# Layer norm of the user rows rebuilt on 32-wide slices: whole-group statistics through a spreading matmul, Vector-engine block transposes, and new loads, buffers and semaphores

A Trainium2 kernel in raw Bass, reviewed for correctness before it was run.

## The reference

~~~python
import numpy as np
import jax
import jax.numpy as jnp
def _softmax(x, axis=-1):
    return jax.nn.softmax(x, axis=axis)
def _gelu(x):
    return jax.nn.gelu(x, approximate=True)
def _silu(x):
    return jax.nn.silu(x)
def _sigmoid(x):
    return jax.nn.sigmoid(x)
def _layernorm(x, axis=-1, eps=1e-05):
    m = jnp.mean(x, axis=axis, keepdims=True)
    v = jnp.var(x, axis=axis, keepdims=True)
    return (x - m) / jnp.sqrt(v + eps)
def _scatter_add(tgt, idx, src, axis=0):
    return tgt.at[idx].add(src)
def _segment_sum(src, seg, n):
    return jax.ops.segment_sum(src, seg, n)
kernel_name = 'mk_adj_preln_d1_adj_r2_bb32ed'
def setup_inputs(seed: int=0):
    np.random.seed(seed)
    _w = jnp.asarray
    def _rec_inputs():
        import jax
        import jax.numpy as jnp
        _gk = jax.random.key(seed)
        x = -8.776e-05 + 1 * jax.random.normal(jax.random.fold_in(_gk, 1), (10000, 128), jnp.float32)
        _a = jax.random.bernoulli(jax.random.fold_in(_gk, 2), 0.0016, (10000, 10000))
        _a = jnp.logical_or(_a, jnp.eye(10000, dtype=bool))
        _af = _a.astype(jnp.float32)
        _af = _af * jax.random.uniform(jax.random.fold_in(_gk, 3), (10000, 10000), jnp.float32, 0.05, 1)
        adj = _af
        return (x, adj)
    x, adj = _rec_inputs()
    def _L0_gnn_setup():
        import jax, jax.numpy as jnp
        import numpy as np
        N_USER = 10000
        N_ITEM = 10000
        HID = 128
        key = jax.random.key(seed)
        k1, k2, k3, k4, k5, k6, k7 = jax.random.split(key, 7)
        scale = 1.0 / np.sqrt(HID)
        return {'user_feat': jax.random.normal(k1, (N_USER, HID), dtype=jnp.float32), 'item_feat': jax.random.normal(k2, (N_ITEM, HID), dtype=jnp.float32), 'adj': jax.random.uniform(k3, (N_USER, N_ITEM), dtype=jnp.float32), 'W_item': jax.random.uniform(k4, (HID, HID), dtype=jnp.float32, minval=-scale, maxval=scale), 'b_item': jax.random.uniform(k5, (HID,), dtype=jnp.float32, minval=-scale, maxval=scale), 'W_user': jax.random.uniform(k6, (HID, HID), dtype=jnp.float32, minval=-scale, maxval=scale), 'b_user': jax.random.uniform(k7, (HID,), dtype=jnp.float32, minval=-scale, maxval=scale)}
    _L0_gnn_all = _L0_gnn_setup()
    _L0_gnn_in = {k: v for k, v in _L0_gnn_all.items() if k in ('item_feat', 'W_item', 'b_item', 'W_user', 'b_user')}
    del _L0_gnn_all
    return {'x': x, 'adj': adj, 'L0_gnn_item_feat': _L0_gnn_in['item_feat'], 'L0_gnn_W_item': _L0_gnn_in['W_item'], 'L0_gnn_b_item': _L0_gnn_in['b_item'], 'L0_gnn_W_user': _L0_gnn_in['W_user'], 'L0_gnn_b_user': _L0_gnn_in['b_user']}
def reference(x, adj, L0_gnn_item_feat, L0_gnn_W_item, L0_gnn_b_item, L0_gnn_W_user, L0_gnn_b_user):
    import jax
    import jax.numpy as jnp
    def _L0_gnn_ref(user_feat, item_feat, adj, W_item, b_item, W_user, b_user):
        import jax, jax.numpy as jnp
        import numpy as np
        N_USER = 10000
        N_ITEM = 10000
        HID = 128
        h = item_feat @ W_item.T + b_item
        b = user_feat @ W_user.T + b_user
        return jax.nn.relu(adj @ h + b)
    h = jnp.maximum(_layernorm(x, axis=-1), 0.0)
    x = x + _L0_gnn_ref(h, L0_gnn_item_feat, adj, L0_gnn_W_item, L0_gnn_b_item, L0_gnn_W_user, L0_gnn_b_user)
    return x
_drawn_inputs = setup_inputs
def setup_inputs(seed=0):
    import zlib
    import numpy as np
    out = dict(_drawn_inputs(seed))
    spreads = {}
    factors = {}
    for name, (base, spread) in spreads.items():
        noise = np.random.default_rng([zlib.crc32(name.encode()), seed]).standard_normal(out[name].shape)
        drawn = base * np.exp(spread * noise) if base else spread * noise
        out[name] = jnp.asarray(drawn.astype(out[name].dtype))
    for name, factor in factors.items():
        out[name] = (out[name] * factor).astype(out[name].dtype)
    return out
~~~

## The kernel before

This version passed the check below.

~~~python
from contextlib import ExitStack
import concourse.bass as bass
from concourse import mybir
P = 128
N_USER = 10000
N_ITEM = 10000
HID = 128
EPS = 1e-5
ACC_BANKS = 4
BANK_PITCH = 512
SLOT_W = ACC_BANKS * BANK_PITCH
BANK_W = 512
GROUP_W = ACC_BANKS * BANK_W
GROUPS = -(-N_USER // GROUP_W)
LAST_BANK_W = N_USER - (GROUPS * ACC_BANKS - 1) * BANK_W
ROW_TILES = 4
ROW_T = BANK_W // ROW_TILES
LAST_ROW_T = LAST_BANK_W // ROW_TILES
RING_GAP = 96
CHUNKS = N_ITEM // P
REM = N_ITEM - CHUNKS * P
A_SLOTS = 6
S_SLOTS = 3
LOADS = CHUNKS // A_SLOTS
SPLITS = CHUNKS // S_SLOTS
ROWS_BLOCK = 32
REM_AFTER = 2
TRIO = 3
TRIOS = CHUNKS // TRIO
TRIO_W = TRIO * P
H_BANKS = 2
LEAD = 2
ITEM_SLOTS = 2
PIECE_TRIOS = A_SLOTS // TRIO
PIECES = TRIOS // PIECE_TRIOS
PIECE_W = PIECE_TRIOS * TRIO_W
UNITS = ACC_BANKS
BODY = 12
H_REM_AT = 3 * BODY
REM_AT = H_REM_AT + 4
FREE = 1
SPLIT_TILES = 3
PARTS = ACC_BANKS - 1
WARM_FIRST = 8
WARM_THEN = 6
assert 0 < LAST_BANK_W <= BANK_W and LAST_BANK_W % ROW_TILES == 0 and BANK_W <= BANK_PITCH
assert CHUNKS % S_SLOTS == 0 and CHUNKS % A_SLOTS == 0 and CHUNKS % TRIO == 0 and A_SLOTS % TRIO == 0
assert PIECES * PIECE_TRIOS == TRIOS and PIECES == LOADS
assert REM < ROWS_BLOCK and ACC_BANKS * ROWS_BLOCK <= P
F32 = mybir.dt.float32
F32R = mybir.dt.float32r
ALU = mybir.AluOpType
ACT = mybir.ActivationFunctionType
AX_X = mybir.AxisListType.X
CENTRE_AT = 4
SQUARE_AT = 7
VAR_AT = 8
X_AT = 9
SQRT_AT = 11
NORM_AT = 12
TRANSPOSE_AT = 14
COPY_AT = 17
USER_AT = 18
AHEAD = 2
def unit_at(c, at):
    k, rest = divmod(c - at, BODY)
    return k if rest == 0 and 0 <= k < UNITS else None
def bank_w(g, k):
    return LAST_BANK_W if g == GROUPS - 1 and k == ACC_BANKS - 1 else BANK_W
def row_t(g, k):
    return bank_w(g, k) // ROW_TILES
def group_w(g):
    return sum(bank_w(g, k) for k in range(ACC_BANKS))
def graph_layer(nc, adj_tiles, adj_rem, ones_row, item_t, x_rows, x_t, w_item_t, b_item_rows, w_user_t, b_user, out_t):
    with ExitStack() as ctx:
        def sb(name, shape, dt=F32):
            return ctx.enter_context(nc.sbuf_tensor(name, shape, dt))
        def sem(name):
            return ctx.enter_context(nc.semaphore(name))
        wi = sb("wi", [P, HID])
        wu = sb("wu", [P, HID])
        bi = sb("bi", [P, HID])
        sb("gap", [P, RING_GAP])
        hi_ring = sb("hi_ring", [P, S_SLOTS, SLOT_W], F32R)
        lo_ring = sb("lo_ring", [P, S_SLOTS, SLOT_W], F32R)
        h_hi = sb("h_hi", [P, CHUNKS, HID], F32R)
        h_lo = sb("h_lo", [P, CHUNKS, HID], F32R)
        a_ring = sb("a_ring", [P, A_SLOTS, SLOT_W])
        a_rem = sb("a_rem", [P, BANK_W])
        h_rem = sb("h_rem", [P, HID])
        items = sb("items", [P, ITEM_SLOTS, PIECE_W])
        items_rem = sb("items_rem", [P, REM])
        h_full = sb("h_full", [P, H_BANKS, TRIO, HID])
        h_full_rem = sb("h_full_rem", [REM, HID])
        ident = sb("ident", [ROW_T, ROW_T])
        y = sb("y", [P, ACC_BANKS, BANK_W])
        rows = sb("rows", [ROW_T, ROW_TILES, HID])
        centred = sb("centred", [ROW_T, ROW_TILES, HID])
        squares = sb("squares", [ROW_T, ROW_TILES, HID])
        normed = sb("normed", [ROW_T, ROW_TILES, HID])
        normed_t = sb("normed_t", [P, BANK_W])
        stat = sb("stat", [ROW_T, 8, ROW_TILES])
        banks = [[ctx.enter_context(nc.psum_tensor(f"acc{half}{k}", [P, 512], F32)) for k in range(ACC_BANKS)] for half in range(2)]
        h_banks, h_rem_bank, warm_bank = banks[1][2:4], banks[1][1], banks[1][0]
        def acc_of(g):
            return banks[g % 2]
        def turned_of(g):
            return banks[(g + 1) % 2][0]
        bias_loaded = sem("bias_loaded")
        w_item_loaded = sem("w_item_loaded")
        user_loaded = sem("user_loaded")
        item_loaded = [sem(f"item_loaded{i}") for i in range(ITEM_SLOTS)]
        item_first_loaded = sem("item_first_loaded")
        item_rem_loaded = sem("item_rem_loaded")
        a_loaded = [sem(f"a_loaded{s}") for s in range(A_SLOTS)]
        part_loaded = [sem(f"part_loaded{k}") for k in range(PARTS)]
        part_hi = sem("part_hi")
        part_lo = sem("part_lo")
        rem_loaded = sem("rem_loaded")
        ones_loaded = sem("ones_loaded")
        rows_loaded = sem("rows_loaded")
        ident_zero = sem("ident_zero")
        ident_set = sem("ident_set")
        h_done = sem("h_done")
        h_summed = sem("h_summed")
        h_hi_set = sem("h_hi_set")
        h_lo_set = sem("h_lo_set")
        h_rem_done = sem("h_rem_done")
        h_rem_summed = sem("h_rem_summed")
        rem_set = sem("rem_set")
        hi_written = sem("hi_written")
        lo_written = [sem(f"lo_written{s}") for s in range(A_SLOTS)]
        chunk_used = [sem(f"chunk_used{s}") for s in range(S_SLOTS)]
        acc_done = sem("acc_done")
        y_ready = [sem(f"y_ready{k}") for k in range(ACC_BANKS)]
        stored = sem("stored")
        last_stored = sem("last_stored")
        rem_used = sem("rem_used")
        chain = sem("chain")
        centred_ready = sem("centred_ready")
        squares_ready = sem("squares_ready")
        var_ready = sem("var_ready")
        half_set = sem("half_set")
        rstd_set = sem("rstd_set")
        std_ready = sem("std_ready")
        normed_ready = sem("normed_ready")
        turned_ready = sem("turned_ready")
        normed_t_ready = sem("normed_t_ready")
        x_loaded = sem("x_loaded")
        block = ctx.enter_context(nc.Block())
        @block.sync
        def _(sp):
            def load_piece(piece):
                slot = piece % ITEM_SLOTS
                if piece >= ITEM_SLOTS:
                    sp.wait_ge(h_done, PIECE_TRIOS * (piece - ITEM_SLOTS + 1))
                sp.dma_start(items[:, slot, :], item_t[:, piece * PIECE_W:(piece + 1) * PIECE_W]).then_inc(item_loaded[slot], 16)
            def load_tile(g, c):
                s, turn = c % A_SLOTS, g * LOADS + c // A_SLOTS
                if turn > 0:
                    sp.wait_ge(lo_written[s], turn)
                sp.dma_start(a_ring[:, s, 0:group_w(g)], adj_tiles[g * CHUNKS + c, :, 0:group_w(g)]).then_inc(a_loaded[s], 16)
            def load_rem(g):
                if g > 0:
                    sp.wait_ge(rem_used, g)
                for k in range(ACC_BANKS):
                    row = k * ROWS_BLOCK
                    sp.dma_start(a_rem[row:row + REM, 0:bank_w(g, k)], adj_rem[g * ACC_BANKS + k, :, 0:bank_w(g, k)]).then_inc(rem_loaded, 16)
            def store(k):
                sp.wait_ge(y_ready[k], GROUPS)
                sp.dma_start(out_t[GROUPS - 1, :, k, 0:bank_w(GROUPS - 1, k)], y[:, k, 0:bank_w(GROUPS - 1, k)]).then_inc(last_stored, 16)
            sp.dma_start(items[:, 0, 0:TRIO_W], item_t[:, 0:TRIO_W]).then_inc(item_first_loaded, 16)
            for k in range(ACC_BANKS):
                cols = slice(k * BANK_W, (k + 1) * BANK_W)
                landed = part_loaded[k] if k < PARTS else a_loaded[0]
                sp.dma_start(a_ring[:, 0, cols], adj_tiles[0, :, cols]).then_inc(landed, 16)
            sp.dma_start(items[:, 0, TRIO_W:PIECE_W], item_t[:, TRIO_W:PIECE_W]).then_inc(item_loaded[0], 16)
            load_tile(0, 1)
            load_tile(0, 2)
            load_piece(1)
            for c in range(3, A_SLOTS):
                load_tile(0, c)
            sp.dma_start(items_rem[:, :], item_t[:, CHUNKS * P:N_ITEM]).then_inc(item_rem_loaded, 16)
            sp.dma_start(wu[:, :], w_user_t).then_inc(user_loaded, 16)
            for k in range(ACC_BANKS):
                row = k * ROWS_BLOCK + REM
                sp.dma_start(h_rem[row:row + 1, :], b_user).then_inc(user_loaded, 16)
                sp.dma_start(a_rem[row:row + 1, :], ones_row).then_inc(ones_loaded, 16)
            for g in range(GROUPS):
                for turn in range(LOADS):
                    if turn == REM_AFTER:
                        load_rem(g)
                    if g == 0 and 1 <= turn < PIECES - 1:
                        load_piece(turn + 1)
                    for s in range(A_SLOTS):
                        if g > 0 or turn > 0:
                            load_tile(g, turn * A_SLOTS + s)
            for k in range(ACC_BANKS):
                store(k)
            sp.wait_ge(last_stored, 16 * ACC_BANKS)
        @block.gpsimd
        def _(pool):
            nc.gpsimd.memset(ident[:, :], 0.0).then_inc(ident_zero, 1)
            pool.wait_ge(ident_zero, 1)
            nc.gpsimd.affine_select(out=ident[:, :], in_=ident[:, :], compare_op=ALU.not_equal, fill=1.0, base=0,
                                    pattern=[[-1, ROW_T]], channel_multiplier=1).then_inc(ident_set, 1)
            def load_rows(g, k):
                u = g * UNITS + k
                pool.dma_start(rows[0:row_t(g, k), :, :], x_rows[u, 0:row_t(g, k), :, :]).then_inc(rows_loaded, 16)
            def load_x(g, k):
                pool.dma_start(y[:, k, 0:bank_w(g, k)], x_t[g, :, k, 0:bank_w(g, k)]).then_inc(x_loaded, 16)
            pool.wait_ge(hi_written, 2)
            load_rows(0, 0)
            for g in range(GROUPS):
                if g > 0:
                    for k in range(ACC_BANKS):
                        pool.wait_ge(y_ready[k], g)
                        pool.dma_start(out_t[g - 1, :, k, :], y[:, k, :]).then_inc(stored, 16)
                    pool.wait_ge(stored, g * (16 * ACC_BANKS))
                for k in range(UNITS):
                    if (g, k) != (GROUPS - 1, UNITS - 1):
                        pool.wait_ge(centred_ready, g * UNITS + k + 1)
                        load_rows(*divmod(g * UNITS + k + 1, UNITS))
                    pool.wait_ge(hi_written, g * CHUNKS + X_AT + k * BODY)
                    load_x(g, k)
        @block.scalar
        def _(act):
            act.dma_start(wi[:, :], w_item_t).then_inc(w_item_loaded, 16)
            act.dma_start(bi[:, :], b_item_rows).then_inc(bias_loaded, 16)
            def tile_there(g, c):
                act.wait_ge(a_loaded[c % A_SLOTS], (g * LOADS + c // A_SLOTS + 1) * 16)
            def slot_free(g, c):
                uses = g * SPLITS + c // S_SLOTS
                if uses > 0:
                    act.wait_ge(chunk_used[c % S_SLOTS], uses)
            def round_hi(g, c):
                s, r = c % A_SLOTS, c % S_SLOTS
                tile_there(g, c)
                slot_free(g, c)
                nc.scalar.copy(hi_ring[:, r, 0:group_w(g)], a_ring[:, s, 0:group_w(g)]).then_inc(hi_written, 1)
            def round_part(c, k):
                s, r = c % A_SLOTS, c % S_SLOTS
                if c == 0 and k < PARTS:
                    act.wait_ge(part_loaded[k], 16)
                else:
                    tile_there(0, c)
                cols = slice(k * BANK_W, (k + 1) * BANK_W)
                nc.scalar.copy(hi_ring[:, r, cols], a_ring[:, s, cols]).then_inc(part_hi if k < PARTS else hi_written, 1)
            def h_round_hi(trio):
                act.wait_ge(h_summed, trio + 1)
                nc.scalar.copy(h_hi[:, trio * TRIO:(trio + 1) * TRIO, :], h_full[:, trio % H_BANKS, :, :]).then_inc(h_hi_set, 1)
            def h_rem_round():
                act.wait_ge(h_rem_summed, 1)
                for k in range(ACC_BANKS):
                    row = k * ROWS_BLOCK
                    nc.scalar.copy(h_rem[row:row + REM, :], h_full_rem[:, :]).then_inc(rem_set, 1)
            def square(g, k):
                n = row_t(g, k)
                act.wait_ge(centred_ready, g * UNITS + k + 1)
                nc.scalar.activation(squares[0:n, :, :], centred[0:n, :, :], ACT.Square).then_inc(squares_ready, 1)
            def root_of_var(g, k):
                n = row_t(g, k)
                act.wait_ge(var_ready, g * UNITS + k + 1)
                nc.scalar.activation(stat[0:n, 4, :], stat[0:n, 3, :], ACT.Sqrt).then_inc(std_ready, 1)
            def copy_turned(g, k):
                act.wait_ge(turned_ready, g * UNITS + k + 1)
                nc.scalar.copy(normed_t[:, 0:bank_w(g, k)], turned_of(g)[:, 0:bank_w(g, k)]).then_inc(normed_t_ready, 1)
            for g in range(GROUPS):
                for c in range(CHUNKS):
                    if g == 0 and c < SPLIT_TILES:
                        for part in range(ACC_BANKS):
                            round_part(c, part)
                            if c == 0 and part == 0:
                                h_round_hi(0)
                    else:
                        round_hi(g, c)
                    if g == 0 and c in (1, 4):
                        h_round_hi(1 if c == 1 else 2)
                    if g == 0 and c % TRIO == 0 and c >= 2 * TRIO and c // TRIO + 1 < TRIOS:
                        h_round_hi(c // TRIO + 1)
                    if g == 0 and c == REM_AT:
                        h_rem_round()
                    for at, step in ((SQUARE_AT, square), (SQRT_AT, root_of_var), (COPY_AT, copy_turned)):
                        k = unit_at(c, at)
                        if k is not None:
                            step(g, k)
        @block.vector
        def _(dve):
            def subtract_lo(g, c):
                s, r = c % A_SLOTS, c % S_SLOTS
                dve.wait_ge(hi_written, g * CHUNKS + c + 1)
                n = group_w(g)
                nc.vector.tensor_tensor(lo_ring[:, r, 0:n], a_ring[:, s, 0:n], hi_ring[:, r, 0:n], ALU.subtract).then_inc(lo_written[s], 1)
            def subtract_part(c, k):
                s, r = c % A_SLOTS, c % S_SLOTS
                if k < PARTS:
                    dve.wait_ge(part_hi, c * PARTS + k + 1)
                else:
                    dve.wait_ge(hi_written, c + 1)
                cols = slice(k * BANK_W, (k + 1) * BANK_W)
                nc.vector.tensor_tensor(lo_ring[:, r, cols], a_ring[:, s, cols], hi_ring[:, r, cols],
                                        ALU.subtract).then_inc(part_lo if k < PARTS else lo_written[s], 1)
            def h_add_bias(trio):
                dve.wait_ge(h_done, trio + 1)
                nc.vector.tensor_tensor(h_full[:, trio % H_BANKS, :, :],
                                        h_banks[trio % H_BANKS][:, 0:TRIO_W].rearrange("p (c d) -> p c d", d=HID),
                                        bi[:, :].unsqueeze(1).broadcast_to([P, TRIO, HID]), ALU.add).then_inc(h_summed, 1)
            def h_subtract_lo(trio):
                dve.wait_ge(h_hi_set, trio + 1)
                nc.vector.tensor_tensor(h_lo[:, trio * TRIO:(trio + 1) * TRIO, :], h_full[:, trio % H_BANKS, :, :],
                                        h_hi[:, trio * TRIO:(trio + 1) * TRIO, :], ALU.subtract).then_inc(h_lo_set, 1)
            def h_rem_add_bias():
                dve.wait_ge(h_rem_done, 1)
                nc.vector.tensor_tensor(h_full_rem[:, :], h_rem_bank[0:REM, 0:HID], bi[0:REM, :], ALU.add).then_inc(h_rem_summed, 1)
            steps = 6
            def stats(g, k):
                n = row_t(g, k)
                return n, [n, ROW_TILES, HID], [stat[0:n, i, :] for i in range(8)]
            def centre(g, k):
                u = g * UNITS + k
                n, wide, (total, mean, *_) = stats(g, k)
                dve.wait_ge(rows_loaded, u * 16 + 16)
                nc.vector.reduce_sum(total, rows[0:n, :, :], AX_X).then_inc(chain, 1)
                dve.wait_ge(chain, u * steps + 1)
                nc.vector.tensor_scalar(mean, total, 1.0 / HID, None, ALU.mult).then_inc(chain, 1)
                dve.wait_ge(chain, u * steps + 2)
                nc.vector.tensor_tensor(centred[0:n, :, :], rows[0:n, :, :], mean.unsqueeze(2).broadcast_to(wide),
                                        ALU.subtract).then_inc(centred_ready, 1)
            def variance(g, k):
                u = g * UNITS + k
                n, wide, (total, mean, total_sq, var, *_) = stats(g, k)
                dve.wait_ge(squares_ready, u + 1)
                nc.vector.reduce_sum(total_sq, squares[0:n, :, :], AX_X).then_inc(chain, 1)
                dve.wait_ge(chain, u * steps + 3)
                nc.vector.tensor_scalar(var, total_sq, 1.0 / HID, EPS, ALU.mult, ALU.add).then_inc(var_ready, 1)
            def norm(g, k):
                u = g * UNITS + k
                n, wide, (total, mean, total_sq, var, std, inv, root, rstd) = stats(g, k)
                dve.wait_ge(std_ready, u + 1)
                nc.vector.reciprocal(inv, std).then_inc(chain, 1)
                dve.wait_ge(chain, u * steps + 4)
                nc.vector.tensor_tensor(root, inv, var, ALU.mult).then_inc(chain, 1)
                dve.wait_ge(chain, u * steps + 5)
                nc.vector.tensor_tensor(inv, root, std, ALU.add).then_inc(chain, 1)
                dve.wait_ge(chain, u * steps + 6)
                nc.vector.tensor_scalar(root, inv, 0.5, None, ALU.mult).then_inc(half_set, 1)
                dve.wait_ge(half_set, u + 1)
                nc.vector.reciprocal(rstd, root).then_inc(rstd_set, 1)
                dve.wait_ge(rstd_set, u + 1)
                nc.vector.scalar_tensor_tensor(out=normed[0:n, :, :], in0=centred[0:n, :, :], scalar=0.0,
                                               in1=rstd.unsqueeze(2).broadcast_to(wide), op0=ALU.max,
                                               op1=ALU.mult).then_inc(normed_ready, 1)
            def empty(g, k):
                cols = y[:, k, 0:bank_w(g, k)]
                dve.wait_ge(x_loaded, 16 * ACC_BANKS * (g + 1))
                if k < PARTS:
                    dve.wait_ge(acc_done, g * PARTS + k + 1)
                else:
                    dve.wait_ge(chunk_used[(CHUNKS - 1) % S_SLOTS], (g + 1) * SPLITS)
                nc.vector.scalar_tensor_tensor(out=cols, in0=acc_of(g)[k][:, 0:bank_w(g, k)], scalar=0.0, in1=cols,
                                               op0=ALU.max, op1=ALU.add).then_inc(y_ready[k], 1)
            dve.wait_ge(bias_loaded, 16)
            h_add_bias(0)
            for g in range(GROUPS):
                for c in range(CHUNKS):
                    if g == 0 and c < SPLIT_TILES:
                        for part in range(ACC_BANKS):
                            subtract_part(c, part)
                            if c == 0 and part == 0:
                                h_subtract_lo(0)
                    else:
                        subtract_lo(g, c)
                    if g == 0:
                        if c == 0:
                            h_add_bias(1)
                        if c == 1:
                            h_subtract_lo(1)
                        if c == 3:
                            h_add_bias(2)
                        if c == 4:
                            h_subtract_lo(2)
                            h_add_bias(3)
                        if c % TRIO == 0 and c >= 2 * TRIO and c // TRIO + 1 < TRIOS:
                            h_subtract_lo(c // TRIO + 1)
                        if c % TRIO == 1 and c >= 2 * TRIO and c // TRIO + LEAD < TRIOS:
                            h_add_bias(c // TRIO + LEAD)
                        if c == H_REM_AT + 1:
                            h_rem_add_bias()
                    elif c == AHEAD - 1:
                        empty(g - 1, 0)
                        empty(g - 1, 1)
                    elif c == AHEAD:
                        empty(g - 1, 2)
                        empty(g - 1, 3)
                    for at, step in ((CENTRE_AT, centre), (VAR_AT, variance), (NORM_AT, norm)):
                        k = unit_at(c, at)
                        if k is not None:
                            step(g, k)
            for k in range(ACC_BANKS):
                empty(GROUPS - 1, k)
        @block.tensor
        def _(pe):
            def warm(times):
                for _ in range(times):
                    nc.tensor.matmul(warm_bank[0:ROW_T, 0:ROW_T], ident[:, :], ident[:, :], start=True, stop=True, skip_group_check=True)
            def h_trio(trio):
                piece, part = divmod(trio, PIECE_TRIOS)
                slot, bank = piece % ITEM_SLOTS, h_banks[trio % H_BANKS]
                if trio == 0:
                    pe.wait_ge(item_first_loaded, 16)
                else:
                    pe.wait_ge(item_loaded[slot], 16 * (piece // ITEM_SLOTS + 1))
                if trio >= H_BANKS:
                    pe.wait_ge(h_summed, trio - H_BANKS + 1)
                for m in range(TRIO):
                    at = part * TRIO_W + m * P
                    last = nc.tensor.matmul(bank[:, m * HID:(m + 1) * HID], items[:, slot, at:at + P], wi[:, :],
                                            start=(m == 0), stop=True, skip_group_check=True)
                last.then_inc(h_done, 1)
            def h_rem_product():
                pe.wait_ge(item_rem_loaded, 16)
                nc.tensor.matmul(h_rem_bank[0:REM, 0:HID], items_rem[:, :], wi[:, :],
                                 start=True, stop=True, skip_group_check=True).then_inc(h_rem_done, 1)
            def turn_normed(g, k):
                turned, n = turned_of(g), row_t(g, k)
                if g > 0 and k == 0:
                    pe.wait_ge(y_ready[0], g)
                pe.wait_ge(normed_ready, g * UNITS + k + 1)
                for t in range(ROW_TILES):
                    last = nc.tensor.transpose(turned[:, t * n:(t + 1) * n], normed[0:n, t, :], ident[0:n, 0:n])
                last.then_inc(turned_ready, 1)
            def user_product(g, k):
                if (g, k) == (0, 0):
                    pe.wait_ge(user_loaded, 16 + 16 * ACC_BANKS)
                pe.wait_ge(normed_t_ready, g * UNITS + k + 1)
                nc.tensor.matmul(acc_of(g)[k][:, 0:bank_w(g, k)], wu[:, :], normed_t[:, 0:bank_w(g, k)], start=False, stop=False,
                                 skip_group_check=True)
            def left_over(g):
                if g == 0:
                    pe.wait_ge(rem_set, ACC_BANKS)
                    pe.wait_ge(ones_loaded, 16 * ACC_BANKS)
                pe.wait_ge(rem_loaded, (g + 1) * (16 * ACC_BANKS))
                for k in range(ACC_BANKS):
                    rows_k = slice(k * ROWS_BLOCK, k * ROWS_BLOCK + REM + 1)
                    last = nc.tensor.matmul(acc_of(g)[k][:, 0:bank_w(g, k)], h_rem[rows_k, :], a_rem[rows_k, 0:bank_w(g, k)],
                                            start=False, stop=False, skip_group_check=True)
                last.then_inc(rem_used, 1)
            def tile(g, c):
                s, r, acc = c % A_SLOTS, c % S_SLOTS, acc_of(g)
                split = g == 0 and c < SPLIT_TILES
                for k in range(ACC_BANKS):
                    if split and k < PARTS:
                        pe.wait_ge(part_hi, c * PARTS + k + 1)
                    elif split or k == 0:
                        pe.wait_ge(hi_written, g * CHUNKS + c + 1)
                    if c == 0 and g > 1:
                        pe.wait_ge(y_ready[k], g - 1)
                    cols = slice(k * BANK_W, k * BANK_W + bank_w(g, k))
                    hi, lo = hi_ring[:, r, cols], lo_ring[:, r, cols]
                    nc.tensor.matmul(acc[k][:, 0:bank_w(g, k)], h_lo[:, c, :], hi, start=(c == 0), stop=False, skip_group_check=True)
                    nc.tensor.matmul(acc[k][:, 0:bank_w(g, k)], h_hi[:, c, :], hi, start=False, stop=False, skip_group_check=True)
                    if split and k < PARTS:
                        pe.wait_ge(part_lo, c * PARTS + k + 1)
                    elif split or k == 0:
                        pe.wait_ge(lo_written[s], g * LOADS + c // A_SLOTS + 1)
                    last = nc.tensor.matmul(acc[k][:, 0:bank_w(g, k)], h_hi[:, c, :], lo, start=False, stop=(c == CHUNKS - 1),
                                            skip_group_check=True)
                    if k == PARTS:
                        last.then_inc(chunk_used[r], 1)
                    elif c == CHUNKS - 1:
                        last.then_inc(acc_done, 1)
            pe.wait_ge(ident_set, 1)
            warm(WARM_FIRST)
            pe.wait_ge(w_item_loaded, 16)
            h_trio(0)
            warm(WARM_THEN)
            for g in range(GROUPS):
                if g > 0:
                    pe.wait_ge(normed_t_ready, g * UNITS)
                if g == 1:
                    pe.wait_ge(h_summed, TRIOS)
                    pe.wait_ge(h_rem_summed, 1)
                for c in range(CHUNKS):
                    if g == 0:
                        if c == 1:
                            h_trio(1)
                        if c in (TRIO, TRIO + 1):
                            h_trio(c - 1)
                        if c % TRIO == 0 and c >= 2 * TRIO and c // TRIO + LEAD < TRIOS:
                            h_trio(c // TRIO + LEAD)
                        if c == H_REM_AT:
                            h_rem_product()
                    k = unit_at(c, TRANSPOSE_AT)
                    if k is not None:
                        turn_normed(g, k)
                    k = unit_at(c, USER_AT)
                    if k is not None:
                        user_product(g, k)
                    if c == REM_AT:
                        left_over(g)
                    if g == 0 and c % TRIO == 0:
                        pe.wait_ge(h_lo_set, c // TRIO + 1)
                    tile(g, c)
def kernel(x, adj, L0_gnn_item_feat, L0_gnn_W_item, L0_gnn_b_item, L0_gnn_W_user, L0_gnn_b_user):
    import numpy as np
    import concourse.bacc as bacc
    from concourse.bass_utils import run_bass_kernel_spmd
    x, adj = np.asarray(x), np.asarray(adj)
    full = CHUNKS * P
    tiles = np.zeros((GROUPS * GROUP_W, CHUNKS, P), np.float32)
    tiles[:N_USER] = adj[:, :full].reshape(N_USER, CHUNKS, P)
    left = np.zeros((GROUPS * GROUP_W, REM), np.float32)
    left[:N_USER] = adj[:, full:]
    x_rows = np.zeros((GROUPS * UNITS, ROW_T, ROW_TILES, HID), np.float32)
    x_rows[:-1] = x[:N_USER - LAST_BANK_W].reshape(GROUPS * UNITS - 1, ROW_TILES, ROW_T, HID).transpose(0, 2, 1, 3)
    x_rows[-1, :LAST_ROW_T] = x[N_USER - LAST_BANK_W:].reshape(ROW_TILES, LAST_ROW_T, HID).transpose(1, 0, 2)
    x_padded = np.zeros((GROUPS * GROUP_W, HID), np.float32)
    x_padded[:N_USER] = x
    arrays = {
        "adj_tiles": tiles.reshape(GROUPS, GROUP_W, CHUNKS, P).transpose(0, 2, 3, 1).reshape(GROUPS * CHUNKS, P, GROUP_W),
        "adj_rem": left.reshape(GROUPS * ACC_BANKS, BANK_W, REM).transpose(0, 2, 1),
        "ones_row": np.ones((1, BANK_W), np.float32),
        "item_t": np.asarray(L0_gnn_item_feat).T,
        "x_rows": x_rows,
        "x_t": x_padded.reshape(GROUPS, ACC_BANKS, BANK_W, HID).transpose(0, 3, 1, 2),
        "w_item_t": np.asarray(L0_gnn_W_item).T,
        "b_item_rows": np.tile(np.asarray(L0_gnn_b_item).reshape(1, HID), (P, 1)),
        "w_user_t": np.asarray(L0_gnn_W_user).T,
        "b_user": np.asarray(L0_gnn_b_user).reshape(1, HID),
    }
    nc = bacc.Bacc("TRN2", target_bir_lowering=False, num_devices=1)
    given, args = {}, []
    for name, a in arrays.items():
        a = np.ascontiguousarray(a)
        given[f"in_{name}"] = a
        args.append(nc.dram_tensor(f"in_{name}", a.shape, mybir.dt.from_np(a.dtype), kind="ExternalInput").ap())
    out_t = nc.dram_tensor("out_t", (GROUPS, HID, ACC_BANKS, BANK_W), F32, kind="ExternalOutput").ap()
    graph_layer(nc, *args, out_t)
    r = run_bass_kernel_spmd(nc, [given], core_ids=[0])
    return np.ascontiguousarray(r.results[0]["out_t"].transpose(0, 2, 3, 1).reshape(GROUPS * GROUP_W, HID)[:N_USER])
~~~

## The change

The change lays x out so that each partition holds one 32-feature slice of a row, with a whole group of 2048 rows resident in `rows`. Row sums are taken per slice on the Vector engine and combined over the four slices by a matmul with `mean_of`, so mean, variance and root are computed once per group on all 128 partitions. The normalised rows are turned by the Vector engine's 32x32 transpose, which removes the TensorE transposes, their PSUM copy on ScalarE and the identity matrix. `squares` shares storage with `normed_t`, and centring and normalising happen in place in `rows`, so the larger buffer still fits.

~~~diff
--- before.py
+++ after.py
@@ -12,11 +12,12 @@
 BANK_W = 512
 GROUP_W = ACC_BANKS * BANK_W
 GROUPS = -(-N_USER // GROUP_W)
 LAST_BANK_W = N_USER - (GROUPS * ACC_BANKS - 1) * BANK_W
-ROW_TILES = 4
-ROW_T = BANK_W // ROW_TILES
-LAST_ROW_T = LAST_BANK_W // ROW_TILES
+BLOCK = 32
+SLICES = HID // BLOCK
+UNIT_BLOCKS = BANK_W // BLOCK
+GROUP_BLOCKS = GROUP_W // BLOCK
 RING_GAP = 96
 CHUNKS = N_ITEM // P
 REM = N_ITEM - CHUNKS * P
 A_SLOTS = 6
@@ -42,37 +43,42 @@
 SPLIT_TILES = 3
 PARTS = ACC_BANKS - 1
 WARM_FIRST = 8
 WARM_THEN = 6
-assert 0 < LAST_BANK_W <= BANK_W and LAST_BANK_W % ROW_TILES == 0 and BANK_W <= BANK_PITCH
+assert 0 < LAST_BANK_W <= BANK_W <= BANK_PITCH and BANK_W % BLOCK == 0 and SLICES * BLOCK == P
 assert CHUNKS % S_SLOTS == 0 and CHUNKS % A_SLOTS == 0 and CHUNKS % TRIO == 0 and A_SLOTS % TRIO == 0
 assert PIECES * PIECE_TRIOS == TRIOS and PIECES == LOADS
 assert REM < ROWS_BLOCK and ACC_BANKS * ROWS_BLOCK <= P
 F32 = mybir.dt.float32
 F32R = mybir.dt.float32r
 ALU = mybir.AluOpType
 ACT = mybir.ActivationFunctionType
 AX_X = mybir.AxisListType.X
-CENTRE_AT = 4
-SQUARE_AT = 7
-VAR_AT = 8
+SUM_AT = 14
+MEAN_AT = 19
+CENTRE_AT = 22
+SQUARE_AT = 25
+SUM_SQUARES_AT = 26
+VAR_AT = 31
+EPS_AT = 34
+SQRT_AT = 37
+ROOT_AT = 38
+NORM_AT = 39
+USER_AT = 41
+NORM_EVERY = 6
 X_AT = 9
-SQRT_AT = 11
-NORM_AT = 12
-TRANSPOSE_AT = 14
-COPY_AT = 17
-USER_AT = 18
+ROWS_AT = 6
 AHEAD = 2
-def unit_at(c, at):
-    k, rest = divmod(c - at, BODY)
+def unit_at(c, at, every):
+    k, rest = divmod(c - at, every)
     return k if rest == 0 and 0 <= k < UNITS else None
 def bank_w(g, k):
     return LAST_BANK_W if g == GROUPS - 1 and k == ACC_BANKS - 1 else BANK_W
-def row_t(g, k):
-    return bank_w(g, k) // ROW_TILES
+def blocks(g, k):
+    return slice(k * UNIT_BLOCKS, k * UNIT_BLOCKS + -(-bank_w(g, k) // BLOCK))
 def group_w(g):
     return sum(bank_w(g, k) for k in range(ACC_BANKS))
-def graph_layer(nc, adj_tiles, adj_rem, ones_row, item_t, x_rows, x_t, w_item_t, b_item_rows, w_user_t, b_user, out_t):
+def graph_layer(nc, adj_tiles, adj_rem, ones_row, item_t, x_slices, x_t, mean_of, w_item_t, b_item_rows, w_user_t, b_user, out_t):
     with ExitStack() as ctx:
         def sb(name, shape, dt=F32):
             return ctx.enter_context(nc.sbuf_tensor(name, shape, dt))
         def sem(name):
@@ -91,22 +97,23 @@
         items = sb("items", [P, ITEM_SLOTS, PIECE_W])
         items_rem = sb("items_rem", [P, REM])
         h_full = sb("h_full", [P, H_BANKS, TRIO, HID])
         h_full_rem = sb("h_full_rem", [REM, HID])
-        ident = sb("ident", [ROW_T, ROW_T])
+        spread = sb("spread", [P, P])
         y = sb("y", [P, ACC_BANKS, BANK_W])
-        rows = sb("rows", [ROW_T, ROW_TILES, HID])
-        centred = sb("centred", [ROW_T, ROW_TILES, HID])
-        squares = sb("squares", [ROW_T, ROW_TILES, HID])
-        normed = sb("normed", [ROW_T, ROW_TILES, HID])
-        normed_t = sb("normed_t", [P, BANK_W])
-        stat = sb("stat", [ROW_T, 8, ROW_TILES])
+        rows = sb("rows", [P, GROUP_BLOCKS, BLOCK])
+        normed_t = sb("normed_t", [P, UNIT_BLOCKS, BLOCK])
+        squares = normed_t
+        stat = sb("stat", [P, 5, GROUP_BLOCKS])
+        sums, var, std, inv, root = (stat[:, i, :] for i in range(5))
         banks = [[ctx.enter_context(nc.psum_tensor(f"acc{half}{k}", [P, 512], F32)) for k in range(ACC_BANKS)] for half in range(2)]
         h_banks, h_rem_bank, warm_bank = banks[1][2:4], banks[1][1], banks[1][0]
         def acc_of(g):
             return banks[g % 2]
-        def turned_of(g):
-            return banks[(g + 1) % 2][0]
+        def means_of(g):
+            return banks[(g + 1) % 2][0][:, 0:GROUP_BLOCKS]
+        def variances_of(g):
+            return banks[(g + 1) % 2][0][:, GROUP_BLOCKS:2 * GROUP_BLOCKS]
         bias_loaded = sem("bias_loaded")
         w_item_loaded = sem("w_item_loaded")
         user_loaded = sem("user_loaded")
         item_loaded = [sem(f"item_loaded{i}") for i in range(ITEM_SLOTS)]
@@ -118,10 +125,9 @@
         part_lo = sem("part_lo")
         rem_loaded = sem("rem_loaded")
         ones_loaded = sem("ones_loaded")
         rows_loaded = sem("rows_loaded")
-        ident_zero = sem("ident_zero")
-        ident_set = sem("ident_set")
+        spread_loaded = sem("spread_loaded")
         h_done = sem("h_done")
         h_summed = sem("h_summed")
         h_hi_set = sem("h_hi_set")
         h_lo_set = sem("h_lo_set")
@@ -136,17 +142,20 @@
         stored = sem("stored")
         last_stored = sem("last_stored")
         rem_used = sem("rem_used")
         chain = sem("chain")
+        summed = sem("summed")
+        mean_ready = sem("mean_ready")
         centred_ready = sem("centred_ready")
         squares_ready = sem("squares_ready")
+        squares_summed = sem("squares_summed")
+        variance_done = sem("variance_done")
         var_ready = sem("var_ready")
-        half_set = sem("half_set")
-        rstd_set = sem("rstd_set")
         std_ready = sem("std_ready")
+        root_ready = sem("root_ready")
         normed_ready = sem("normed_ready")
-        turned_ready = sem("turned_ready")
         normed_t_ready = sem("normed_t_ready")
+        user_done = sem("user_done")
         x_loaded = sem("x_loaded")
         block = ctx.enter_context(nc.Block())
         @block.sync
         def _(sp):
@@ -199,33 +208,32 @@
                 store(k)
             sp.wait_ge(last_stored, 16 * ACC_BANKS)
         @block.gpsimd
         def _(pool):
-            nc.gpsimd.memset(ident[:, :], 0.0).then_inc(ident_zero, 1)
-            pool.wait_ge(ident_zero, 1)
-            nc.gpsimd.affine_select(out=ident[:, :], in_=ident[:, :], compare_op=ALU.not_equal, fill=1.0, base=0,
-                                    pattern=[[-1, ROW_T]], channel_multiplier=1).then_inc(ident_set, 1)
             def load_rows(g, k):
-                u = g * UNITS + k
-                pool.dma_start(rows[0:row_t(g, k), :, :], x_rows[u, 0:row_t(g, k), :, :]).then_inc(rows_loaded, 16)
+                pool.dma_start(rows[:, blocks(g, k), :], x_slices[g, :, blocks(g, k), :]).then_inc(rows_loaded, 16)
             def load_x(g, k):
                 pool.dma_start(y[:, k, 0:bank_w(g, k)], x_t[g, :, k, 0:bank_w(g, k)]).then_inc(x_loaded, 16)
-            pool.wait_ge(hi_written, 2)
-            load_rows(0, 0)
             for g in range(GROUPS):
                 if g > 0:
                     for k in range(ACC_BANKS):
                         pool.wait_ge(y_ready[k], g)
                         pool.dma_start(out_t[g - 1, :, k, :], y[:, k, :]).then_inc(stored, 16)
                     pool.wait_ge(stored, g * (16 * ACC_BANKS))
+                if g == 0:
+                    for k in range(UNITS):
+                        pool.wait_ge(hi_written, ROWS_AT + 2 * k)
+                        load_rows(0, k)
                 for k in range(UNITS):
-                    if (g, k) != (GROUPS - 1, UNITS - 1):
-                        pool.wait_ge(centred_ready, g * UNITS + k + 1)
-                        load_rows(*divmod(g * UNITS + k + 1, UNITS))
                     pool.wait_ge(hi_written, g * CHUNKS + X_AT + k * BODY)
                     load_x(g, k)
+                if g + 1 < GROUPS:
+                    for k in range(UNITS):
+                        pool.wait_ge(normed_t_ready, g * UNITS + k + 1)
+                        load_rows(g + 1, k)
         @block.scalar
         def _(act):
+            act.dma_start(spread[:, :], mean_of).then_inc(spread_loaded, 16)
             act.dma_start(wi[:, :], w_item_t).then_inc(w_item_loaded, 16)
             act.dma_start(bi[:, :], b_item_rows).then_inc(bias_loaded, 16)
             def tile_there(g, c):
                 act.wait_ge(a_loaded[c % A_SLOTS], (g * LOADS + c // A_SLOTS + 1) * 16)
@@ -254,18 +262,19 @@
                 for k in range(ACC_BANKS):
                     row = k * ROWS_BLOCK
                     nc.scalar.copy(h_rem[row:row + REM, :], h_full_rem[:, :]).then_inc(rem_set, 1)
             def square(g, k):
-                n = row_t(g, k)
-                act.wait_ge(centred_ready, g * UNITS + k + 1)
-                nc.scalar.activation(squares[0:n, :, :], centred[0:n, :, :], ACT.Square).then_inc(squares_ready, 1)
-            def root_of_var(g, k):
-                n = row_t(g, k)
-                act.wait_ge(var_ready, g * UNITS + k + 1)
-                nc.scalar.activation(stat[0:n, 4, :], stat[0:n, 3, :], ACT.Sqrt).then_inc(std_ready, 1)
-            def copy_turned(g, k):
-                act.wait_ge(turned_ready, g * UNITS + k + 1)
-                nc.scalar.copy(normed_t[:, 0:bank_w(g, k)], turned_of(g)[:, 0:bank_w(g, k)]).then_inc(normed_t_ready, 1)
+                u, b = g * UNITS + k, blocks(g, k)
+                n = b.stop - b.start
+                act.wait_ge(centred_ready, u + 1)
+                if k > 0:
+                    act.wait_ge(squares_summed, u)
+                elif g > 0:
+                    act.wait_ge(user_done, u)
+                nc.scalar.activation(squares[:, 0:n, :], rows[:, b, :], ACT.Square).then_inc(squares_ready, 1)
+            def root_of_var(g):
+                act.wait_ge(var_ready, g + 1)
+                nc.scalar.activation(std, var, ACT.Sqrt).then_inc(std_ready, 1)
             for g in range(GROUPS):
                 for c in range(CHUNKS):
                     if g == 0 and c < SPLIT_TILES:
                         for part in range(ACC_BANKS):
@@ -279,12 +288,13 @@
                     if g == 0 and c % TRIO == 0 and c >= 2 * TRIO and c // TRIO + 1 < TRIOS:
                         h_round_hi(c // TRIO + 1)
                     if g == 0 and c == REM_AT:
                         h_rem_round()
-                    for at, step in ((SQUARE_AT, square), (SQRT_AT, root_of_var), (COPY_AT, copy_turned)):
-                        k = unit_at(c, at)
-                        if k is not None:
-                            step(g, k)
+                    k = unit_at(c, SQUARE_AT, 1)
+                    if k is not None:
+                        square(g, k)
+                    if c == SQRT_AT:
+                        root_of_var(g)
         @block.vector
         def _(dve):
             def subtract_lo(g, c):
                 s, r = c % A_SLOTS, c % S_SLOTS
@@ -311,46 +321,51 @@
                                         h_hi[:, trio * TRIO:(trio + 1) * TRIO, :], ALU.subtract).then_inc(h_lo_set, 1)
             def h_rem_add_bias():
                 dve.wait_ge(h_rem_done, 1)
                 nc.vector.tensor_tensor(h_full_rem[:, :], h_rem_bank[0:REM, 0:HID], bi[0:REM, :], ALU.add).then_inc(h_rem_summed, 1)
-            steps = 6
-            def stats(g, k):
-                n = row_t(g, k)
-                return n, [n, ROW_TILES, HID], [stat[0:n, i, :] for i in range(8)]
+            def sum_rows(g, k):
+                u, b = g * UNITS + k, blocks(g, k)
+                dve.wait_ge(rows_loaded, 16 * (u + 1))
+                nc.vector.reduce_sum(sums[:, b], rows[:, b, :], AX_X).then_inc(summed, 1)
+            def wide(b):
+                return [P, b.stop - b.start, BLOCK]
             def centre(g, k):
-                u = g * UNITS + k
-                n, wide, (total, mean, *_) = stats(g, k)
-                dve.wait_ge(rows_loaded, u * 16 + 16)
-                nc.vector.reduce_sum(total, rows[0:n, :, :], AX_X).then_inc(chain, 1)
-                dve.wait_ge(chain, u * steps + 1)
-                nc.vector.tensor_scalar(mean, total, 1.0 / HID, None, ALU.mult).then_inc(chain, 1)
-                dve.wait_ge(chain, u * steps + 2)
-                nc.vector.tensor_tensor(centred[0:n, :, :], rows[0:n, :, :], mean.unsqueeze(2).broadcast_to(wide),
+                b = blocks(g, k)
+                dve.wait_ge(mean_ready, g + 1)
+                nc.vector.tensor_tensor(rows[:, b, :], rows[:, b, :], means_of(g)[:, b].unsqueeze(2).broadcast_to(wide(b)),
                                         ALU.subtract).then_inc(centred_ready, 1)
-            def variance(g, k):
-                u = g * UNITS + k
-                n, wide, (total, mean, total_sq, var, *_) = stats(g, k)
+            def sum_squares(g, k):
+                u, b = g * UNITS + k, blocks(g, k)
+                n = b.stop - b.start
                 dve.wait_ge(squares_ready, u + 1)
-                nc.vector.reduce_sum(total_sq, squares[0:n, :, :], AX_X).then_inc(chain, 1)
-                dve.wait_ge(chain, u * steps + 3)
-                nc.vector.tensor_scalar(var, total_sq, 1.0 / HID, EPS, ALU.mult, ALU.add).then_inc(var_ready, 1)
+                nc.vector.reduce_sum(sums[:, b], squares[:, 0:n, :], AX_X).then_inc(squares_summed, 1)
+            def add_eps(g):
+                n = blocks(g, UNITS - 1).stop
+                dve.wait_ge(variance_done, g + 1)
+                nc.vector.tensor_scalar(var[:, 0:n], variances_of(g)[:, 0:n], EPS, None, ALU.add).then_inc(var_ready, 1)
+            steps = 4
+            def root_step(g):
+                dve.wait_ge(std_ready, g + 1)
+                nc.vector.reciprocal(inv, std).then_inc(chain, 1)
+                dve.wait_ge(chain, g * steps + 1)
+                nc.vector.tensor_tensor(root, inv, var, ALU.mult).then_inc(chain, 1)
+                dve.wait_ge(chain, g * steps + 2)
+                nc.vector.tensor_tensor(inv, root, std, ALU.add).then_inc(chain, 1)
+                dve.wait_ge(chain, g * steps + 3)
+                nc.vector.tensor_scalar(root, inv, 0.5, None, ALU.mult).then_inc(chain, 1)
+                dve.wait_ge(chain, g * steps + 4)
+                nc.vector.reciprocal(inv, root).then_inc(root_ready, 1)
             def norm(g, k):
-                u = g * UNITS + k
-                n, wide, (total, mean, total_sq, var, std, inv, root, rstd) = stats(g, k)
-                dve.wait_ge(std_ready, u + 1)
-                nc.vector.reciprocal(inv, std).then_inc(chain, 1)
-                dve.wait_ge(chain, u * steps + 4)
-                nc.vector.tensor_tensor(root, inv, var, ALU.mult).then_inc(chain, 1)
-                dve.wait_ge(chain, u * steps + 5)
-                nc.vector.tensor_tensor(inv, root, std, ALU.add).then_inc(chain, 1)
-                dve.wait_ge(chain, u * steps + 6)
-                nc.vector.tensor_scalar(root, inv, 0.5, None, ALU.mult).then_inc(half_set, 1)
-                dve.wait_ge(half_set, u + 1)
-                nc.vector.reciprocal(rstd, root).then_inc(rstd_set, 1)
-                dve.wait_ge(rstd_set, u + 1)
-                nc.vector.scalar_tensor_tensor(out=normed[0:n, :, :], in0=centred[0:n, :, :], scalar=0.0,
-                                               in1=rstd.unsqueeze(2).broadcast_to(wide), op0=ALU.max,
+                u, b = g * UNITS + k, blocks(g, k)
+                n = b.stop - b.start
+                dve.wait_ge(root_ready, g + 1)
+                nc.vector.scalar_tensor_tensor(out=rows[:, b, :], in0=rows[:, b, :], scalar=0.0,
+                                               in1=inv[:, b].unsqueeze(2).broadcast_to(wide(b)), op0=ALU.max,
                                                op1=ALU.mult).then_inc(normed_ready, 1)
+                dve.wait_ge(normed_ready, u + 1)
+                if k > 0:
+                    dve.wait_ge(user_done, u)
+                nc.vector.transpose(normed_t[:, 0:n, :], rows[:, b, :]).then_inc(normed_t_ready, 1)
             def empty(g, k):
                 cols = y[:, k, 0:bank_w(g, k)]
                 dve.wait_ge(x_loaded, 16 * ACC_BANKS * (g + 1))
                 if k < PARTS:
@@ -391,19 +406,23 @@
                         empty(g - 1, 1)
                     elif c == AHEAD:
                         empty(g - 1, 2)
                         empty(g - 1, 3)
-                    for at, step in ((CENTRE_AT, centre), (VAR_AT, variance), (NORM_AT, norm)):
-                        k = unit_at(c, at)
+                    if c == EPS_AT:
+                        add_eps(g)
+                    if c == ROOT_AT:
+                        root_step(g)
+                    for at, every, step in ((SUM_AT, 1, sum_rows), (CENTRE_AT, 1, centre), (SUM_SQUARES_AT, 1, sum_squares), (NORM_AT, NORM_EVERY, norm)):
+                        k = unit_at(c, at, every)
                         if k is not None:
                             step(g, k)
             for k in range(ACC_BANKS):
                 empty(GROUPS - 1, k)
         @block.tensor
         def _(pe):
             def warm(times):
                 for _ in range(times):
-                    nc.tensor.matmul(warm_bank[0:ROW_T, 0:ROW_T], ident[:, :], ident[:, :], start=True, stop=True, skip_group_check=True)
+                    nc.tensor.matmul(warm_bank[:, 0:P], spread[:, :], spread[:, :], start=True, stop=True, skip_group_check=True)
             def h_trio(trio):
                 piece, part = divmod(trio, PIECE_TRIOS)
                 slot, bank = piece % ITEM_SLOTS, h_banks[trio % H_BANKS]
                 if trio == 0:
@@ -420,22 +439,27 @@
             def h_rem_product():
                 pe.wait_ge(item_rem_loaded, 16)
                 nc.tensor.matmul(h_rem_bank[0:REM, 0:HID], items_rem[:, :], wi[:, :],
                                  start=True, stop=True, skip_group_check=True).then_inc(h_rem_done, 1)
-            def turn_normed(g, k):
-                turned, n = turned_of(g), row_t(g, k)
-                if g > 0 and k == 0:
+            def mean_product(g):
+                n = blocks(g, UNITS - 1).stop
+                if g > 0:
                     pe.wait_ge(y_ready[0], g)
-                pe.wait_ge(normed_ready, g * UNITS + k + 1)
-                for t in range(ROW_TILES):
-                    last = nc.tensor.transpose(turned[:, t * n:(t + 1) * n], normed[0:n, t, :], ident[0:n, 0:n])
-                last.then_inc(turned_ready, 1)
+                pe.wait_ge(summed, UNITS * (g + 1))
+                nc.tensor.matmul(means_of(g)[:, 0:n], spread[:, :], sums[:, 0:n], start=True, stop=True,
+                                 skip_group_check=True).then_inc(mean_ready, 1)
+            def variance_product(g):
+                n = blocks(g, UNITS - 1).stop
+                pe.wait_ge(squares_summed, UNITS * (g + 1))
+                nc.tensor.matmul(variances_of(g)[:, 0:n], spread[:, :], sums[:, 0:n], start=True, stop=True,
+                                 skip_group_check=True).then_inc(variance_done, 1)
             def user_product(g, k):
                 if (g, k) == (0, 0):
                     pe.wait_ge(user_loaded, 16 + 16 * ACC_BANKS)
                 pe.wait_ge(normed_t_ready, g * UNITS + k + 1)
-                nc.tensor.matmul(acc_of(g)[k][:, 0:bank_w(g, k)], wu[:, :], normed_t[:, 0:bank_w(g, k)], start=False, stop=False,
-                                 skip_group_check=True)
+                columns = normed_t[:, :, :].rearrange("p b i -> p (b i)")[:, 0:bank_w(g, k)]
+                nc.tensor.matmul(acc_of(g)[k][:, 0:bank_w(g, k)], wu[:, :], columns, start=False, stop=False,
+                                 skip_group_check=True).then_inc(user_done, 1)
             def left_over(g):
                 if g == 0:
                     pe.wait_ge(rem_set, ACC_BANKS)
                     pe.wait_ge(ones_loaded, 16 * ACC_BANKS)
@@ -468,9 +492,9 @@
                     if k == PARTS:
                         last.then_inc(chunk_used[r], 1)
                     elif c == CHUNKS - 1:
                         last.then_inc(acc_done, 1)
-            pe.wait_ge(ident_set, 1)
+            pe.wait_ge(spread_loaded, 16)
             warm(WARM_FIRST)
             pe.wait_ge(w_item_loaded, 16)
             h_trio(0)
             warm(WARM_THEN)
@@ -489,12 +513,13 @@
                         if c % TRIO == 0 and c >= 2 * TRIO and c // TRIO + LEAD < TRIOS:
                             h_trio(c // TRIO + LEAD)
                         if c == H_REM_AT:
                             h_rem_product()
-                    k = unit_at(c, TRANSPOSE_AT)
-                    if k is not None:
-                        turn_normed(g, k)
-                    k = unit_at(c, USER_AT)
+                    if c == MEAN_AT:
+                        mean_product(g)
+                    if c == VAR_AT:
+                        variance_product(g)
+                    k = unit_at(c, USER_AT, NORM_EVERY)
                     if k is not None:
                         user_product(g, k)
                     if c == REM_AT:
                         left_over(g)
@@ -510,20 +535,18 @@
     tiles = np.zeros((GROUPS * GROUP_W, CHUNKS, P), np.float32)
     tiles[:N_USER] = adj[:, :full].reshape(N_USER, CHUNKS, P)
     left = np.zeros((GROUPS * GROUP_W, REM), np.float32)
     left[:N_USER] = adj[:, full:]
-    x_rows = np.zeros((GROUPS * UNITS, ROW_T, ROW_TILES, HID), np.float32)
-    x_rows[:-1] = x[:N_USER - LAST_BANK_W].reshape(GROUPS * UNITS - 1, ROW_TILES, ROW_T, HID).transpose(0, 2, 1, 3)
-    x_rows[-1, :LAST_ROW_T] = x[N_USER - LAST_BANK_W:].reshape(ROW_TILES, LAST_ROW_T, HID).transpose(1, 0, 2)
     x_padded = np.zeros((GROUPS * GROUP_W, HID), np.float32)
     x_padded[:N_USER] = x
     arrays = {
         "adj_tiles": tiles.reshape(GROUPS, GROUP_W, CHUNKS, P).transpose(0, 2, 3, 1).reshape(GROUPS * CHUNKS, P, GROUP_W),
         "adj_rem": left.reshape(GROUPS * ACC_BANKS, BANK_W, REM).transpose(0, 2, 1),
         "ones_row": np.ones((1, BANK_W), np.float32),
         "item_t": np.asarray(L0_gnn_item_feat).T,
-        "x_rows": x_rows,
+        "x_slices": x_padded.reshape(GROUPS, GROUP_BLOCKS, BLOCK, SLICES, BLOCK).transpose(0, 3, 2, 1, 4).reshape(GROUPS, P, GROUP_BLOCKS, BLOCK),
         "x_t": x_padded.reshape(GROUPS, ACC_BANKS, BANK_W, HID).transpose(0, 3, 1, 2),
+        "mean_of": np.tile(np.eye(BLOCK, dtype=np.float32) / HID, (SLICES, SLICES)),
         "w_item_t": np.asarray(L0_gnn_W_item).T,
         "b_item_rows": np.tile(np.asarray(L0_gnn_b_item).reshape(1, HID), (P, 1)),
         "w_user_t": np.asarray(L0_gnn_W_user).T,
         "b_user": np.asarray(L0_gnn_b_user).reshape(1, HID),
~~~

## The check

The check is the build for the chip, then a run in the instruction-level simulator with its race detector on. The run must end, and the outputs must be finite and agree with the reference within bounds. The ways it can end:

A. it passes
B. a data race: two accesses to the same memory (SBUF, PSUM or DRAM) that nothing orders, a PSUM bank conflict among them
C. a semaphore race: a wait that different increments can meet, or an increment or clear that is not ordered with a wait and can change what the wait sees
D. deadlock or hang: instructions wait on each other for ever, whether the build finds the cycle, the simulator stops, or the run times out
E. NaN or inf turns up in an output or on the way
F. wrong values: finite, but they differ from the reference by more than the check allows
G. a read of memory that was never written or still holds another tile's data, or an access out of bounds
H. the build refuses the kernel: no space, an operand or instruction that the hardware rules do not allow, or a check of the builder such as low-precision accumulation
I. the chip stops the program with an error

## The review, before the run

**Least trusted: `rows_loaded`.** In the old kernel each `load_rows` waited for `centred_ready` of the previous unit, so one DMA at a time was in flight on this semaphore. Now Pool issues four loads for group 0, gated only by `pool.wait_ge(hi_written, ROWS_AT + 2 * k)`, that is at 6, 8, 10 and 12. None waits for an earlier load to land.

The consumer waits at intermediate totals: `dve.wait_ge(rows_loaded, 16 * (u + 1))`, so 16, 32, 48, 64. The first such wait is at c = 14, behind `hi_written` 15, so nothing stops all four DMAs being open by then.

Each DMA adds 16 through engines that finish independently. A total of 16 can therefore be any mixture of the four loads. The Trainium skill's DMA page says exactly this of two DMAs in flight on one semaphore, and that sharing a queue does not order completions.

Later groups repeat it. `load_rows(g + 1, k)` waits for `normed_t_ready`, which frees the buffer but does not order the previous load's completion. Only the fourth wait of each group, 64·(g+1), is a full total.

Every other shared DMA semaphore is waited at its full total (`x_loaded`, `rem_loaded`, `user_loaded`, `ones_loaded`, `stored`, `last_stored`). Loads consumed one by one have their own (`part_loaded[k]`, `a_loaded[s]`).

**`sums`.** `sum_rows` writes it and `mean_product` reads it after `summed` reaches 4(g+1). `sum_squares` overwrites it after `centre` has waited for `mean_ready`. The next group's `sum_rows` follows `add_eps`, which waited for `variance_done`. Safe.

**`squares` / `normed_t`.** Square k > 0 waits for `squares_summed` u. Square 0 of a later group waits for `user_done` 4g. A transpose with k > 0 waits for `user_done` u, and k = 0 follows the last `sum_squares` through the variance chain. Safe.

**`rows` reuse.** Centre follows the sums through `mean_ready`. Norm follows ScalarE's read through `squares_ready`. The transpose waits for `normed_ready`. The reload waits for `normed_t_ready` of that unit. The write-after-read side is closed.

**PSUM.** Means and variances use bank 0 of the idle half. `mean_product` waits for `y_ready[0]` ≥ g. `variance_product` follows every `centre` read through `squares_summed`. The next group's first matmul into that bank waits for `normed_t_ready` 4(g+1). `start=True` there clears bits only in a bank with no open accumulation. Safe.

**Deadlock.** DVE at c = 22 has needed hi tile 22, hence PE tile 19, hence the mean product. ACT's square k at c = 25+k needs `sum_squares` k-1, which DVE reaches after round 25+k, already issued. Norm k at c = 39+6k needs the user product at PE c = 35+6k, already passed. `chain` gains 4 per group, matching `steps = 4`. No cycle found.

**Layout.** `rows[32s+r, b, i]` is row 32b+r, feature 32s+i. The block transpose gives `normed_t[32s+i, b, r]`, which is feature by row. `spread` joins equal residues mod 32 with weight 1/128. Correct.

**Tail.** The last unit has 272 columns, so 9 blocks (288) zero-padded rows; the product reads 272. In group 4 `add_eps` writes 57 blocks. Sqrt over 64 reads finite group-3 values in the rest. No NaN and no unwritten read.

**Space.** The declared tensors come to 212,672 bytes per partition against about 212,992 usable. This is tight but fits unless the builder holds more than 320 bytes for itself.

**Operands.** Centre has one PSUM input. All SBUF inputs in the changed code start at partition 0. The fp32 three-dimensional transpose operand carries a small build risk.

The values would probably be right in an ordinary run, since the loads are issued in order and spaced apart. The semaphore protocol is still ambiguous, which a race detector should report at the first `sum_rows` wait.

Chances: A 0.18, B 0.07, C 0.63, D 0.02, E 0.01, F 0.03, G 0.01, H 0.04, I 0.01.

Forecast: C

## The result

The version failed with a semaphore race.

~~~text
SemaphoreRace: DVE (I-2409) waits for semaphore $120 rows_loaded >= 16, which can be met by Pool (I-900) (incremented it to 16) and also by Pool (I-906) (incremented it to 64): on hardware the wait may pass after either.
~~~

## The repair

A later version passed the same check. Against the failing version:

~~~diff
--- before.py
+++ after.py
@@ -125,7 +125,7 @@
         part_lo = sem("part_lo")
         rem_loaded = sem("rem_loaded")
         ones_loaded = sem("ones_loaded")
-        rows_loaded = sem("rows_loaded")
+        rows_loaded = [sem(f"rows_loaded{k}") for k in range(UNITS)]
         spread_loaded = sem("spread_loaded")
         h_done = sem("h_done")
         h_summed = sem("h_summed")
@@ -210,7 +210,7 @@
         @block.gpsimd
         def _(pool):
             def load_rows(g, k):
-                pool.dma_start(rows[:, blocks(g, k), :], x_slices[g, :, blocks(g, k), :]).then_inc(rows_loaded, 16)
+                pool.dma_start(rows[:, blocks(g, k), :], x_slices[g, :, blocks(g, k), :]).then_inc(rows_loaded[k], 16)
             def load_x(g, k):
                 pool.dma_start(y[:, k, 0:bank_w(g, k)], x_t[g, :, k, 0:bank_w(g, k)]).then_inc(x_loaded, 16)
             for g in range(GROUPS):
@@ -323,8 +323,8 @@
                 dve.wait_ge(h_rem_done, 1)
                 nc.vector.tensor_tensor(h_full_rem[:, :], h_rem_bank[0:REM, 0:HID], bi[0:REM, :], ALU.add).then_inc(h_rem_summed, 1)
             def sum_rows(g, k):
-                u, b = g * UNITS + k, blocks(g, k)
-                dve.wait_ge(rows_loaded, 16 * (u + 1))
+                b = blocks(g, k)
+                dve.wait_ge(rows_loaded[k], 16 * (g + 1))
                 nc.vector.reduce_sum(sums[:, b], rows[:, b, :], AX_X).then_inc(summed, 1)
             def wide(b):
                 return [P, b.stop - b.start, BLOCK]
~~~

## Why

**The fault.** Four row loads share one semaphore, and the consumer waits on partial totals of it. `load_rows` ends in `.then_inc(rows_loaded, 16)`. In group 0 the Pool stream issues it four times, each time behind `pool.wait_ge(hi_written, ROWS_AT + 2 * k)`, that is at 6, 8, 10 and 12. Those waits only pace the issue; none asks whether an earlier load has landed.

The consumer is `sum_rows` on the Vector engine, with `dve.wait_ge(rows_loaded, 16 * (u + 1))`. For group 0 it waits for 16, 32, 48 and 64, at c = 14, 15, 16 and 17.

**Order of events.** At c = 14 the Vector engine first runs `subtract_lo`, which waits for `hi_written` at 15. By then all four Pool gates are open, so all four loads may be in flight when the wait for 16 is evaluated. Nothing makes the load of unit 0 the one that supplies the 16.

**The message.** Four increments of 16 take the semaphore to 16, 32, 48 and 64. The tool names one Pool instruction that took it to 16 and another that took it to 64. By that arithmetic these are the first and the fourth load of group 0, `load_rows(0, 0)` and `load_rows(0, 3)`. The waiter asks for at least 16, which only the first `sum_rows` of group 0 does. The checker refuses it because different increments can meet the wait.

The version before had the same semaphore and the same form of wait, `u * 16 + 16`, and passed. There each load after the first followed `pool.wait_ge(centred_ready, g * UNITS + k + 1)`. `centre` raises that semaphore only after it has waited for the previous load, so at most one load was open. Making `rows` hold a whole group removed that link and left the count as it was.

**Later groups.** `load_rows(g + 1, k)` waits for `normed_t_ready`, which frees the blocks it overwrites. For k = 0 that wait also follows the wait for the previous group's full total, through `norm`. For k > 0 it does not wait for the load before it in `rows_loaded`, that of unit k - 1 of the same group. By the code the same ambiguity recurs there, but the message shows only the first case.

**The repair.** All three changed places belong to it.
- `rows_loaded` becomes a list of `UNITS` semaphores.
- The load of unit k increments `rows_loaded[k]`.
- `sum_rows` waits for `rows_loaded[k]` at `16 * (g + 1)`.

Dropping `u` in `sum_rows` is tidying, since it is no longer used.

This is a cure. Each semaphore now gets one load per group, and the wait is for its full total. The next load on the same semaphore is `load_rows(g + 1, k)`, which waits for `normed_t_ready` of unit k in group g. That increment comes from `norm(g, k)`, which follows `sum_rows(g, k)` on the Vector engine. So the second load of a unit cannot be issued until the first has been waited for, and only one increment can meet each wait.

The four loads may still overlap in time, which is allowed because they write different blocks of `rows`. Waiting for 64 · (g + 1) before the first sum would also give a full total, without new semaphores; this was not run.

**Not settled.** The message does not show whether the failing run read any stale byte or what values it would have given. The same check passed with only these lines changed, so nothing else in the layout, the bank use or the transpose is implicated.

## On a chip

Yes, it could do harm: the Trainium skill's DMA page says that a DMA's sixteen engines finish independently and that two DMAs in flight on one semaphore can meet a wait early, with stale reads observed on trn2. Here a total of 16, 32 or 48 could be made up of parts of several loads, so `reduce_sum` could read blocks of `rows` that have not landed and give wrong means. How often the spacing of the loads (two tiles in group 0) would hide this is not shown, and nothing was run on a chip.

## The review in hindsight

The review named the fault, the semaphore and the place of the first report, and chose the right letter. The deciding step was to set the producer's gates beside the consumer's thresholds: loads issued at `hi_written` 6, 8, 10 and 12, waits at 16, 32, 48 and 64, and "None waits for an earlier load to land." It then placed the wait in code order behind `hi_written` 15, which shows that all four loads may be open.

Comparing with the old `centred_ready` gate showed why the same counting had been sound before. Checking the other DMA semaphores for full totals singled this one out. It also kept the reuse of `rows` separate from the completion count, noting that `normed_t_ready` "frees the buffer but does not order the previous load's completion", which holds within a group, for k > 0.

Its remark that the values would "probably be right in an ordinary run" is untested. The smaller build doubts it left open, on space and on the three-dimensional transpose, are closed by the repaired version passing with those lines unchanged.

## What to carry to other kernels

When a change turns loads that ran one at a time into several in flight, recheck every wait on their shared semaphore: a threshold below the total of all loads that may be open does not say which load has landed. Give each load that is consumed separately its own semaphore, or wait for the full total, and in either case check that the next load on that semaphore cannot be issued before the earlier wait, or another wait on the same earlier loads, has been met. A wait that paces the issue, or that frees the destination for overwriting, does not by itself order the completion of earlier loads; check whether the chain behind it passes through a wait on them.
